# A change to a kernel

A Trainium2 kernel in Tile. Each change is traced through the code before it is run; then its result is given, and at the end why.

## The inputs

From the reference program:

~~~python
kernel_name = 'mk_gnn_ffn_d1_gnn_r16_04af3c'
~~~

The reference program's inputs, by name, type and shape:

~~~text
x: float32 [3125, 256]
src: int32 [100000]
dst: int32 [100000]
edge_type_4: int32 [100000]
L0_gnn_weights: float32 [4, 4, 256, 256]
L0_gnn_roots: float32 [4, 256, 256]
L0_gnn_biases: float32 [4, 256]
L0_gnn_ln_gamma: float32 [4, 256]
L0_gnn_ln_beta: float32 [4, 256]
L0_ffn_gamma: float32 [256]
L0_ffn_beta: float32 [256]
L0_ffn_Wr: float32 [256, 8]
L0_ffn_br: float32 [8]
L0_ffn_W1: float32 [8, 256, 512]
L0_ffn_b1: float32 [8, 512]
L0_ffn_W2: float32 [8, 512, 256]
L0_ffn_b2: float32 [8, 256]
~~~

## The kernel

This version passes the check below. Parts that the changes do not touch are left out, as marked.

~~~python
import math
from contextlib import ExitStack
import concourse.bass as bass
import concourse.tile as tile
from concourse import mybir
from concourse.bass import ds
from concourse.masks import make_identity
from concourse._compat import with_exitstack
F32 = mybir.dt.float32
F16 = mybir.dt.float16
I32 = mybir.dt.int32
U32 = mybir.dt.uint32
# ... lines 13 to 15 left out
AX = mybir.AxisListType
PSUM = bass.MemoryType.PSUM
DRAM = bass.MemoryType.DRAM
P = 128
N, D, E, R, DEPTH = 3125, 256, 100000, 4, 4
NT = (N + P - 1) // P
NROW = NT * P
PAD = NROW - N
NSLOT = (E + P - 1) // P
NEXP, HID = 8, 512
EPS = 1e-5
WIN = 24
SCALE = 64.0
WS, XS, HS = 512.0, 16.0, 4.0
# ... lines 30 to 36 stand in the diff
FS = 16.0
NKEY = R * NT
def expected_dst(k):
    u = min(1.0, k / E)
    return PAD + N * u * u, 2 * N * u * math.sqrt(max(u * (1 - u), 0.0) / E)
def dense_slots():
    for t in range(NSLOT, 0, -2):
        m, s = expected_dst(P * t)
        if m + 6 * s + 2 <= ND:
            return t
T0 = dense_slots()
NPAIR = (NSLOT - T0) // 2
HSB = 4
SOURCES = [*range(NDT, NT - 4), *reversed(range(NDT)), *range(NT - 4, NT)]
LATE = 3
FILL_BY, DENSE_BY, SPARE = 0.78, (1.0, .95, .95, .95), (0, 0.12, 0.12, 0)
GR = 16
NS = P // GR
# ... lines 55 to 60 stand in the diff
    for v in range(PAD, ND):
        u = [E * math.sqrt(min(1.0, (k - PAD) / N)) for k in range(v, v + BWMAX + 1)]
        cum = [k - u[0] for k in u]
        most, least = ([k + d * 6 * math.sqrt(k) for k in cum] for d in (1, -1))
        first = int(u[0] - 6 * math.sqrt(u[0] * (1 - u[0] / E))) // P
        for w in range(1, min(BWMAX, P - v % P) + 1):
            m = max(0, min(-(-(int(most[w]) + GR) // P), T0 + 1 - max(first, 0)))
            runs = []
            for i in range(m):
                a, b = 0, w
# ... lines 71 to 88 left out
NGR = T0 * P // GR
# ... lines 90 to 92 left out
def plan_windows():
    tiles, hi = [], []
    for q in range(NPAIR):
        m, s = expected_dst(P * (T0 + 2 * q))
# ... lines 97 to 102 left out
TILE_OF, SEGW = plan_windows()
OVER = SEGW - P
@with_exitstack
def body(ctx, tc, x, src, dst, etype, gw, groot, gbias, ggam, gbet,
# ... lines 107 to 109 left out
    xds = [dram.tile([NROW, D], F32, name=f"xd{i}") for i in range(DEPTH + 1)]
    tabs = [dram.tile([NROW, 2 * D], F16, name=f"tab{i}") for i in range(DEPTH)]
    const = ctx.enter_context(tc.tile_pool(name="const", bufs=1))
    ident = const.tile([P, P], F32, name="ident")
    make_identity(nc, ident)
    nc.scalar.preload_act_table_set("natural_log_exp_and_others")
    iota_s = const.tile([P, P, HSB], F16, name="iota_s")
    nc.gpsimd.iota(iota_s, pattern=[[1, P], [0, HSB]], base=0, channel_multiplier=0, allow_small_or_imprecise_dtypes=True)
    ones_h = const.tile([P, P], F16, name="ones_h")
    nc.vector.memset(ones_h, 1.0)
    one_f = const.tile([P, P], F32, name="one_f")
    nc.vector.memset(one_f, 1.0)
    inv = const.tile([P, NT, R], F32, name="inv")
    okc = const.tile([P, 5], F32, name="okc")
    rvec = const.tile([P, 2, D], F32, name="rvec")
    nc.sync.dma_start(rvec[:, 0], bass.AP(tensor=fgam.tensor, offset=fgam.offset, ap=[[0, P], [1, D]]))
    nc.sync.dma_start(rvec[:, 1], bass.AP(tensor=fbet.tensor, offset=fbet.offset, ap=[[0, P], [1, D]]))
    wrs = const.tile([P, 2, NEXP], F32, name="wrs")
    nc.sync.dma_start(wrs, wr.rearrange("(k p) e -> p k e", p=P))
    brs = const.tile([P, NEXP], F32, name="brs")
    nc.sync.dma_start(brs, bass.AP(tensor=br.tensor, offset=br.offset, ap=[[0, P], [1, NEXP]]))
    tv = const.tile([P, NT, 8], F32, name="tv")
    ti = const.tile([P, NT, 8], U32, name="ti")
    xtab = dram.tile([NROW, 2 * D], F16, name="xtab")
    badi = const.tile([1, 1], I32, name="badi")
    NSC = 7 * P
    csr = dram.tile([P, NSC], I32, name="csr")
    cdr = dram.tile([2, P, NSC], F32, name="cdr")
    cflat = dram.tile([2, (T0 + 1) * P], F32, name="cflat")
    ctab = dram.tile([NGR + 1, 2, P], F32, name="ctab")
    otab = dram.tile([P, (NPAIR + OB - 1) // OB, R * WIN, HSB], F16, name="otab")
    wtab = dram.tile([P, NEXP, WCOL], F16, name="wtab")
    wsq = const.tile([P, 2, 2 * NEXP], F32, name="wsq")
    want = const.tile([1, 5], F32, name="want")
    wgq = const.tile([P, 2 * (R + 1) * DEPTH], F32, name="wgq")
    ident_h = const.tile([P, P], F16, name="ident_h")
    nc.vector.tensor_copy(ident_h, ident)
    bd = const.tile([P, 4], F32, name="bd")
    def row_bcast(ap, n, p=P):
        return bass.AP(tensor=ap.tensor, offset=ap.offset, ap=[[0, p], [1, n]])
    xres = const.tile([P, NT, D], F32, name="xres")
    order = {}
    def load_x(t, j):
        if j == 0:
            nc.gpsimd.memset(t, 0.0)
        a = PAD if j == 0 else 0
        nc.sync.dma_start(t[a:], x[j * P + a - PAD:(j + 1) * P - PAD, :])
    def layernorm(pool, z, src_ap, tag, gam, bet, twice=False):
# ... lines 158 to 168 left out
        nc.scalar.activation(y, a, AF.Exp, scale=-0.5)
# ... lines 170 to 177 left out
    def load_split(pool, stage, l, into):
        wt = pool.tile([P, 2, R + 1, 2, D], F16, tag="wt", name="wth")
        vec = pool.tile([P, 3, D], F32, tag="vec", name="vec")
        into[l] = wt, vec
        for i, a in enumerate((gbias, ggam, gbet)):
            nc.sync.dma_start(vec[:, i, :], row_bcast(a[l], D))
        for r in (R, *range(R)):
            for h in range(2):
                t = stage.tile([P, D], F32, tag="ex", name="wst")
                nc.sync.dma_start(t, (gw[l, r] if r < R else groot[l])[h * P:(h + 1) * P, :])
                nc.scalar.activation(wt[:, 0, r, h], t, AF.Copy, scale=WG)
# ... lines 189 to 192 left out
    def put_x(y, j, l, to):
        hl = to[:, j]
        order["a"] = nc.scalar.activation(hl[:, :D], y, AF.Copy, scale=SCALE)
        nc.vector.scalar_tensor_tensor(hl[:, D:], y, SCALE, hl[:, :D], op0=ALU.mult, op1=ALU.subtract)
        nc.sync.dma_start(tabs[l][j * P:(j + 1) * P], hl)
    def load_layer(pool, l):
# ... lines 199 to 203 left out
        for i, a in enumerate((gbias, ggam, gbet)):
            nc.scalar.dma_start(vec[:, i, :], row_bcast(a[l], D))
        return wt, vec
    def route_tile(pool, ps, tag, x1, j):
# ... lines 208 to 211 left out
        hl = pool.tile([P, 2 * D], F16, tag="rh", name="hlx", bufs=2)
        nc.scalar.activation(hl[:, :D], xn, AF.Copy, scale=XS)
        nc.vector.scalar_tensor_tensor(hl[:, D:], xn, XS, hl[:, :D], op0=ALU.mult, op1=ALU.subtract)
        nc.sync.dma_start(xtab[j * P:(j + 1) * P], hl)
        pt = ps.tile([P, 2, P], F32, tag=tag, name="ptx")
        for h in range(2):
            nc.tensor.transpose(pt[:, h], xn[:, h * P:(h + 1) * P], ident)
        xT = pool.tile([P, 2, P], F32, tag="rt", name="xTx", bufs=2)
        nc.scalar.activation(xT[:], pt[:], AF.Copy)
# ... lines 221 to 235 left out
    def finish_tile(pool, ps, l, j, agg, wt, vec, isc, between=None, routes=None,
                    xhl=None, to=None, tags=("pt", 1, "po", 2)):
# ... lines 238 to 242 left out
        if l == DEPTH - 1:
# ... lines 244 to 246 left out
        pt = ps.tile([P, 4, P], F32, tag=tags[0], name="pt", bufs=tags[1])
        pr = pt[:, 2:4, :].rearrange("p a b -> p (a b)")
        if xhl is None:
            for h in range(2):
                nc.tensor.transpose(pt[:, h], xt[:, h * P:(h + 1) * P], ident)
            xT = pool.tile([P, 2, P], F32, tag="xT", name="xT")
            nc.scalar.activation(xT[:], pt[:, 0:2], AF.Copy)
        else:
            ph = pt[:, 0:2, :].rearrange("p a b -> p (a b)").bitcast(F16).rearrange("p (a b) -> p a b", b=P)
            for h in range(4):
                i = nc.tensor.transpose(ph[:, h], xhl[:, j, h * P:(h + 1) * P], ident_h)
                in_order("x", i)
                order["x"] = i
            xT = pool.tile([P, 2, 2, P], F16, tag="xT", name="xTs")
            nc.scalar.activation(xT, ph.rearrange("p (a b) n -> p a b n", a=2), AF.Copy)
            got = [agg(r) for r in range(2)]
        po = [ps.tile([P, 2, D], F32, tag=tags[2], name="po", bufs=tags[3]) for _ in range(2)]
        def product(o, lhs, r):
            for h in range(2):
                for k, (a, b) in enumerate(((0, 0), (0, 1), (1, 0))):
# ... lines 267 to 271 left out
        if xhl is None:
# ... lines 273 to 295 left out
        nc.scalar.activation(ex, z, AF.Relu, scale=-1.0)
        nc.scalar.activation(ex, ex, AF.Exp, scale=-1.0)
# ... lines 298 to 302 left out
        if l == DEPTH - 1:
# ... lines 304 to 306 left out
        elif l < DEPTH - 1:
            put_x(y, j, l + 1, to)
        yield
        if l == DEPTH - 1:
            if routes:
                routes[1].append(route_tile(routes[0], ps, "pg", y, j))
            else:
                yield from route_tile(pool, ps, "pt", y, j)
    def count_rows(ps, j, row, scale):
        pc = ps.tile([P, R], F32, tag="pt", name="pc", bufs=1)
        for r in range(R):
            nc.tensor.matmul(pc[:, r:r + 1], row(r), one_f[0:1, 0:1], start=True, stop=True)
        nc.vector.tensor_scalar(inv[:, j, :], pc[:, :], 1.0, scale, op0=ALU.max, op1=ALU.mult)
        nc.vector.reciprocal(inv[:, j, :], inv[:, j, :])
    fast = ctx.enter_context(ExitStack())
    gat = fast.enter_context(tc.tile_pool(name="gat", bufs=1))
    parts = [gat.tile([P, NT, 2 * D], F16, name=f"xhl{i}") for i in range(2)]
    xhl = parts[0]
    code = const.tile([P, NPAIR, 2], F16, name="code")
    gsrc = const.tile([P, NSLOT - T0], I32, name="gsrc")
    offs = const.tile([1, (NPAIR + 2) // 3, 4], U8, name="offs")
    nc.vector.memset(offs, 0.0)
    iota_b = {}
    for w in range(1, BWMAX + 1):
        iota_b[w] = gat.tile([P, NKEY, w], F16, name=f"iota_b{w}")
        nc.gpsimd.iota(iota_b[w], pattern=[[1, NKEY], [NKEY, w]], base=0, channel_multiplier=0,
                       allow_small_or_imprecise_dtypes=True)
    ki = gat.tile([P, NQG], I32, name="ki")
    pv = gat.tile([P, 2, NQG], F32, name="pv")
    with tc.tile_pool(name="prep", bufs=1) as prep, tc.tile_pool(name="pps", bufs=2, space=PSUM) as pps:
# ... lines 337 to 342 left out
        for name, a, pad in (("s", src, 0), ("d", dst, 0), ("r", etype, 200)):
            raw = prep.tile([P, 7, P], I32, tag="raw", name="raw" + name, bufs=3)
# ... lines 345 to 347 left out
            f = (E - k) // P
            nc.scalar.dma_start(raw[:f, G, :], a[k:k + f * P].rearrange("(p e) -> p e", e=P))
            k += f * P
            nc.scalar.dma_start(raw[f:f + 1, G, :E - k], a[k:E].rearrange("(o e) -> o e", o=1))
# ... lines 352 to 360 left out
        for c, d in cuts:
# ... lines 362 to 367 left out
            nc.scalar.activation(y, a, AF.Exp, scale=-0.5)
# ... lines 369 to 373 left out
            for j in range(c, d):
# ... lines 375 to 377 left out
                else:
                    nc.scalar.activation(xall[:, j], xall[:, j], AF.Identity, bias=a[:, j - c:j - c + 1],
                                         scale=b[:, j - c:j - c + 1])
            nc.scalar.activation(xhl[:, c:d, :D], xall[:, c:d], AF.Copy, scale=SCALE)
            nc.vector.scalar_tensor_tensor(xhl[:, c:d, D:], xall[:, c:d], SCALE, xhl[:, c:d, :D],
                                           op0=ALU.mult, op1=ALU.subtract)
            nc.sync.dma_start(tabs[0][c * P:d * P].rearrange("(j p) d -> p j d", p=P), xhl[:, c:d])
        cs_i = prep.tile([P, NSC], I32, name="cs_i")
# ... lines 386 to 394 left out
        for rf, col in zip(rfs, (cs_i, cd, cr)):
            for g in range(0, 7, 4):
                w = min(4, 7 - g)
                pt = pps.tile([P, 4, P], F32, tag="ptr", name="ptr")
                for i in range(w):
                    nc.tensor.transpose(pt[:, i, :], rf[:, g + i, :], ident)
                nc.vector.tensor_copy(col[:, g * P:(g + w) * P], pt[:, :w, :].rearrange("p a b -> p (a b)"))
        nc.vector.tensor_copy(gsrc, cs_i[:, T0:NSLOT])
        sel = prep.tile([P, NS + 1, P], F32, name="sel")
        for i, row in enumerate((*range(GR - 1, P, GR), 0)):
            nc.vector.tensor_copy(sel[:, i], ident[:, row:row + 1].to_broadcast([P, P]))
        cds = cd[:, T0:NSLOT].rearrange("p (q two) -> p q two", two=2)
# ... lines 407 to 412 left out
        nc.vector.tensor_scalar(off, off, 0.0, float(SEGW - WIN), op0=ALU.max, op1=ALU.min)
# ... lines 414 to 418 left out
        nc.vector.scalar_tensor_tensor(code, cr[:, T0:NSLOT].rearrange("p (q two) -> p q two", two=2), float(WIN), rel,
                                       op0=ALU.mult, op1=ALU.add)
        ct = prep.tile([P, 2, 4, P], F32, name="ct")
        cb = prep.tile([P, 2, 4, P], I32, name="cb")
        nc.vector.tensor_copy(cb[:, 0], rfs[0][:, :4])
        nc.vector.tensor_scalar(cb[:, 1], cb[:, 0], 7, None, op0=ALU.arith_shift_right)
        nc.vector.tensor_scalar(cb[:, 0], cb[:, 0], P - 1, None, op0=ALU.bitwise_and)
# ... lines 426 to 428 left out
        f = T0 // P
        padrow = prep.tile([1, 2 * P], F32, name="padrow")
        nc.vector.memset(padrow, -1.0)
        for a in range(2):
            cf = cflat[a]
            nc.scalar.dma_start(cf[0:f * P * P].rearrange("(g p e) -> p g e", p=P, e=P), ct[:, a, :f])
            nc.scalar.dma_start(cf[f * P * P:T0 * P].rearrange("(p e) -> p e", e=P), ct[:T0 - f * P, a, f])
            nc.scalar.dma_start(cf[T0 * P:(T0 + 1) * P].rearrange("(o e) -> o e", o=1), padrow[:, :P])
# ... lines 437 to 447 left out
        for i in range(NS):
            pb = pps.tile([P, 512], F32, tag="pb", name="pb")
            nc.tensor.matmul(pb[:, :T0], sel[:, i], cd[:, :T0], start=True, stop=True)
            for g in range(NBG):
                junk = prep.tile([P, T0], F16, tag="junk", name="junk", bufs=2)
                nc.vector.tensor_scalar(junk, pb[:, :T0], bv[:, g:g + 1], 0.0, op0=ALU.is_lt, op1=ALU.add,
                                        accum_out=kq[:, g, i:i + 1])
        ks = prep.tile([P, NBG], F32, name="ks")
        nc.vector.tensor_reduce(ks, kq, axis=AX.X, op=ALU.add)
        pk = pps.tile([P, NQG], F32, tag="pb", name="pk")
        eqs = []
        for g in range(NBG):
            eq = prep.tile([P, NQG * P], F32, tag="eq", name="eq", bufs=NBG)
            nc.vector.tensor_scalar(eq, pbr, bid[:, g:g + 1], None, op0=ALU.is_equal)
# ... lines 462 to 470 left out
        last = E - (NSLOT - 1) * P
# ... lines 472 to 477 left out
        nc.vector.tensor_reduce(nok[:, 0:1], okf[:, :2 * NPAIR - 1], axis=AX.X, op=ALU.add)
        nc.vector.tensor_copy(nok[:last, 1:2], okf[:last, 2 * NPAIR - 1:])
        nc.vector.tensor_reduce(okc[:, 0:1], nok, axis=AX.X, op=ALU.add)
        gb = prep.tile([P, 2, DEPTH * D], F32, name="gb")
        nc.sync.dma_start(gb[:, 0], row_bcast(ggam, DEPTH * D))
        nc.sync.dma_start(gb[:, 1], row_bcast(gbet, DEPTH * D))
        nc.vector.scalar_tensor_tensor(gb, gb, -1.0, gb, op0=ALU.mult, op1=ALU.max)
        mx = prep.tile([P, 2, DEPTH], F32, name="mx")
        nc.vector.tensor_reduce(mx, gb.rearrange("p a (l d) -> p a l d", d=D), axis=AX.X, op=ALU.max)
        nc.vector.tensor_reduce(bd[:, 0:2], mx, axis=AX.X, op=ALU.add)
        nc.vector.scalar_tensor_tensor(bd[:, 2:3], bd[:, 0:1], 16.0, bd[:, 1:2], op0=ALU.mult, op1=ALU.add)
        nc.vector.tensor_scalar(bd[:, 2:3], bd[:, 2:3], 17.0 + DEPTH, None, op0=ALU.add)
        nc.vector.tensor_scalar(okc[:, 1:2], bd[:, 2:3], BOUND, None, op0=ALU.is_lt)
        nc.sync.dma_start(csr, cs_i)
        nc.sync.dma_start(cdr[0], cd)
        nc.sync.dma_start(cdr[1], cr)
    big = fast.enter_context(tc.tile_pool(name="big", bufs=1))
    adjd = dram.tile([NDT, P, R, NT * P], F8, name="adjd")
    cntd = big.tile([P, NDT, R], F32, name="cntd")
    both = big.tile([P, 2, R, P], F32, name="both")
    cntb = big.tile([P, R], F32, name="cntb")
    with tc.tile_pool(name="fw", bufs=2) as fw, \
            tc.tile_pool(name="gb", bufs=11) as gbp, tc.tile_pool(name="seg", bufs=2) as segp, \
            tc.tile_pool(name="fps", bufs=2, space=PSUM) as fps:
        LOOK = 3
        adds = []
        weights = {}
        early = {}
        filled = [False] * NDT
# ... lines 507 to 515 stand in the diff
                    g = q // P
                    qr = aux.tile([P, 2, P], F32, tag="qr", name="qr", bufs=2)
                    nc.gpsimd.indirect_dma_start(
                        out=qr.rearrange("p a e -> p (a e)"), out_offset=None,
                        in_=ctab.rearrange("g a e -> g (a e)"),
                        in_offset=bass.IndirectOffsetOnAxis(ap=ki[:, g:g + 1], axis=0))
                    nc.vector.tensor_scalar(qr[:, 1], qr[:, 1], pv[:, 0, g:g + 1], None, op0=ALU.subtract)
                    pt = fps.tile([P, 2, P], F32, tag="pt", name="pt", bufs=1)
                    for k in range(2):
                        nc.tensor.transpose(pt[:, k, :], qr[:, k, :], ident)
                    qh = aux.tile([P, P], F16, tag="qh", name="qh", bufs=1)
# ... lines 527 to 539 stand in the diff
                m = len(runs)
                j, k = divmod(start, P)
                if k + w == P:
                    cnts[j] = aux.tile([P, NKEY, P], F8, tag="cnts", name="cnts", bufs=3)
                    if j == 0:
                        nc.scalar.activation(cnts[0][:, :, :PAD], iota_b[1].to_broadcast([P, NKEY, PAD]), AF.Copy,
                                             scale=0.0, saturate=False)
                cols = cnts[j][:, :, k:k + w]
                if m == 0:
                    nc.scalar.activation(cols, iota_b[w], AF.Copy, scale=0.0, saturate=False)
                    continue
                pa = fps.tile([P, NKEY, w], F32, tag="pd", name="pa", bufs=3)
                for i, (a, b) in enumerate(runs):
                    while made is None or made < min(q + AHEAD, NQ - 1):
                        made = 0 if made is None else made + 1
                        one_hots(made)
                    nc.tensor.matmul(pa[:, :, a:b], *ahead.pop(q), start=i == 0, stop=i == m - 1)
# ... lines 557 to 559 left out
                nc.scalar.activation(cols, pa, AF.Copy, scale=FS, saturate=False)
# ... lines 561 to 564 left out
        def count_dense(j):
            pc = fps.tile([P, R], F32, tag="pt", name="pc", bufs=1)
            for r in range(R):
                for s in range(NT):
                    nc.tensor.matmul(pc[:, r:r + 1], cnts[j][:, r * NT + s], ones_h[:, 0:1],
                                     start=s == 0, stop=s == NT - 1)
            nc.vector.tensor_scalar(cntd[:, j, :], pc, 1.0 / FS, None, op0=ALU.mult)
            if j == NDT - 1:
                nc.vector.tensor_add(inv[:, j, :], cntd[:, j, :], cntb)
            else:
                nc.vector.tensor_copy(inv[:, j, :], cntd[:, j, :])
            nc.vector.tensor_scalar(inv[:, j, :], inv[:, j, :], 1.0, SCALE, op0=ALU.max, op1=ALU.mult)
            nc.vector.reciprocal(inv[:, j, :], inv[:, j, :])
        def dense_tiles(aux, adjp, xhl, j, w, keep, known):
            ag = aux.tile([P, R, 2, 2, w * P], F16, tag="ag", name="ags")
            keep.append(ag)
            step = 2 // w
            def counts(r, s):
                return given[r][:, :, s, :] if given else cnts[j][:, r * NT + s]
            given = None if j in cnts else early.pop(j, None) or load_group(adjp, j, w)
            def products(pd, r, r0, h, these):
                for i, s in enumerate(these):
                    for part in range(2):
                        c = part * D + h * P
                        nc.tensor.matmul(pd[:, r - r0, h], xhl[:, s, c:c + P], counts(r, s),
                                         start=s == SOURCES[0] and part == 0, stop=s == SOURCES[-1] and part == 1)
                    if i % 5 == 4 or i == len(these) - 1:
                        yield w * (i % 5 + 1) / 5
            begun = {}
            if w == 2 and j + w == NDT:
                for r in range(3):
                    begun[r] = fps.tile([P, step, 2, w * P], F32, tag="pd", name="pd", bufs=3)
                    yield from products(begun[r], r, r, 0, SOURCES[:-LATE])
                yield "begun"
            for r0 in range(0, R, step):
                pd = begun.get(r0) or fps.tile([P, step, 2, w * P], F32, tag="pd", name="pd", bufs=3)
                for r in range(r0, r0 + step):
                    for h in range(2):
                        yield from products(pd, r, r0, h, SOURCES[-LATE:] if r0 in begun and h == 0 else SOURCES)
                if j + w == NDT:
                    while not known:
                        yield None
                    for r in range(r0, r0 + step):
                        part = pd[:, r - r0, :, (w - 1) * P:]
                        nc.vector.tensor_add(part, part, both[:, :, r])
                hi, lo = (ag[:, r0:r0 + step, a] for a in range(2))
                nc.scalar.activation(hi, pd, AF.Copy, scale=AG / (SCALE * FS))
                nc.vector.scalar_tensor_tensor(lo, pd, AG / (SCALE * FS), hi, op0=ALU.mult, op1=ALU.subtract)
        def weight_chunk(aux, i):
            e, c = divmod(i, 4)
            t = aux.tile([P, 512], F32, tag="bgt", name="bgt")
# ... lines 616 to 621 left out
            o = aux.tile([P, 1024], F16, tag="bgo", name="bgo")
            o4 = o.rearrange("p (k s c) -> p k s c", s=2, k=1 if c < 2 else 2)
            nc.scalar.activation(o4[:, :, 0], t3, AF.Copy, scale=WS)
# ... lines 625 to 628 left out
        def load_group(pool, j, w):
            given = {}
            for r in range(R):
                given[r] = pool.tile([P, 2, NT, P], F8, tag="adj", name="adj", bufs=ABUFS)[:, :w]
                nc.sync.dma_start(given[r].rearrange("p j s d -> p j (s d)"),
                                  adjd[j:j + w, :, r].rearrange("j p e -> p j e"))
            return given
        def drain(w):
            while w:
                for _ in w.pop(0):
                    pass
        def layer(l, aux, wl, adjp):
# ... lines 641 to 643 left out
            more = load_split(wl, fw, l + 1, weights) if 0 < l < DEPTH - 1 else iter(())
            xhl, nxt = parts[l % 2], parts[1 - l % 2]
            work = []
            routes = []
            boundary = []
            held = {}
            wide = 2 if l else 1
            def stage_a(q):
                g2, o2 = [], []
                if q % OB == 0:
                    oo = held["o"] = gbp.tile([P, R * WIN, HSB], F16, tag="oo", name="oo", bufs=OBUFS)
                    if l:
                        nc.sync.dma_start(oo, otab[:, q // OB])
                    else:
# ... lines 658 to 660 left out
                        nc.vector.tensor_tensor(
                            oo[:, :, :w], iota_s[:, :R * WIN, :w],
                            code[:, q:q + w // 2].rearrange("p q two -> p (q two)")[:, None, :].to_broadcast([P, R * WIN, w]),
                            op=ALU.is_equal)
                        nc.sync.dma_start(otab[:, q // OB], oo)
                oo = held["o"]
                for i in range(2):
                    g = gbp.tile([P, 2 * D], F16, tag="g", name="g")
                    nc.gpsimd.indirect_dma_start(
                        out=g, out_offset=None, in_=tabs[l],
                        in_offset=bass.IndirectOffsetOnAxis(ap=gsrc[:, 2 * q + i:2 * q + i + 1], axis=0))
# ... lines 672 to 674 left out
            def stage_b(q, seg):
                g2, o2 = held.pop(q)
                m = 3 if l == 0 else 2
                pg = fps.tile([P, m, R * WIN], F32, tag="pg", name="pg", bufs=2)
# ... lines 679 to 686 left out
                if q % 3 == 0:
                    with ExitStack() as behind:
                        if len(adds) >= 4:
                            behind.enter_context(tc.issue_after(adds[-4].ins))
                        held["v"] = nc.vector.value_load(offs[0:1, q // 3].bitcast(I32), min_val=0, max_val=2**24 - 1)
                v = held["v"]
                v = (v % 256, v // 256 % 256, v // 65536)[q % 3]
                v = nc.s_assert_within(v, min_val=0, max_val=SEGW - WIN,
                                       skip_runtime_bounds_check_because="places are cut to this range")
                d = seg[:, :, :, ds(v, WIN)]
                adds.append(nc.vector.tensor_add(d, d, pg.rearrange("p h (r w) -> p h r w", r=R)))
            def finish(j, agg):
                tags = {"tags": ("pg", 2, "pd", 3)} if j == NT - 1 else {}
                return finish_tile(fw, fps, l, j, agg, wt, vec, inv, more_fill if l == 0 else None,
                                   (aux, routes) if l == DEPTH - 1 else None, xhl, nxt, **tags)
            def dense_all():
                for top in range(NDT, 0, -wide):
                    w = min(wide, top)
                    j = top - w
                    while l == 0 and not filled[j]:
                        yield None
                    keep = []
                    for c in dense_tiles(aux, adjp, xhl, j, w, keep, boundary):
                        yield c
                    if l == 0:
                        count_dense(j)
                        yield 1
                    ag = keep[0]
                    for k in reversed(range(w)):
                        part = ag[..., k * P:(k + 1) * P]
                        for i, _ in enumerate(finish(j + k, lambda r, o=part: lambda h, a: o[:, r, a, h])):
                            yield 6 if i == 1 else 0
            def next_counts(j, cseg):
                if j < NDT:
                    pc = fps.tile([P, R], F32, tag="pt", name="pc", bufs=1)
                    for r in range(R):
                        nc.tensor.matmul(pc[:, r:r + 1], cseg[0:1, r, :P], one_f[0:1, 0:1], start=True, stop=True)
                    nc.vector.tensor_copy(cntb, pc)
                else:
                    count_rows(fps, j, lambda r: cseg[0:1, r, :P], SCALE)
            def from_seg(j, t):
                if j < NDT:
                    nc.scalar.activation(both, t[:, :2, :, :P], AF.Copy, scale=FS)
                    boundary.append(j)
                else:
                    def parts(r):
                        sh = aux.tile([P, 2, 2, P], F16, tag="sh", name="sh", bufs=2)
                        nc.scalar.activation(sh[:, 0], t[:, :2, r, :P], AF.Copy, scale=AG / SCALE)
# ... lines 735 to 737 left out
                    for i, _ in enumerate(finish(j, parts)):
# ... lines 739 to 751 left out
            fill = fill_blocks(aux) if l == 0 else iter(())
            seg = None
            cur = TILE_OF[0] - 1
            rate = (NDT * (R * 2 * 5 + (l == 0)) - (30 - 6 * LATE / 5 if l else 0) + 6 * NT) / (NPAIR * DENSE_BY[l])
# ... lines 756 to 768 left out
            for q in range(NPAIR + LOOK):
# ... lines 770 to 773 left out
                    continue
                while cur < TILE_OF[b]:
                    cur += 1
                    old = seg
                    drain(work)
                    if old is not None:
                        if l == 0:
                            next_counts(cur - 1, old[:, 2])
                        work.append(from_seg(cur - 1, old))
                    seg = segp.tile([P, 2 if l else 3, R, SEGW], F32, tag="seg", name="seg")
# ... lines 784 to 790 stand in the diff
                for _ in range(2):
                    if work:
                        c = next(work[0], None)
                        if c is None:
                            work.pop(0)
                        else:
                            due -= c
                if q >= NPAIR // 2 and q % 4 == 0:
                    next(more, None)
                fdue[0] = advance(fill, fdue[0] + frate)
                due = advance(dense, due + rate)
                bdue += SPARE[l]
                while bdue >= 1 and spare:
                    fn, i = spare.pop(0)
                    with tc.issue_after(order["a"].ins):
                        fn(aux, i)
# ... lines 807 to 809 left out
            if 0 < l < DEPTH - 1:
                early[NDT - 2] = load_group(adjp, NDT - 2, 2)
            while l == DEPTH - 1 and spare:
                fn, i = spare.pop(0)
                fn(aux, i)
            if l == 0:
                next_counts(cur, seg[:, 2])
            work.append(from_seg(cur, seg))
            drain(work)
            while routes:
                step_routes(len(routes))
        with tc.tile_pool(name="wl0", bufs=1) as wl, tc.tile_pool(name="aux", bufs=1) as aux:
            layer(0, aux, wl, None)
        with tc.tile_pool(name="wl", bufs=2) as wl, tc.tile_pool(name="adj", bufs=1) as adjp:
            for l in range(1, DEPTH):
                with tc.tile_pool(name="aux", bufs=1) as aux:
                    layer(l, aux, wl, adjp)
        mxs = big.tile([P, 1], F32, name="mxs")
        nc.vector.tensor_reduce(okc[:, 2:3], cntd, axis=AX.XY, op=ALU.add)
        nc.vector.tensor_reduce(bd[:, 3:4], inv, axis=AX.XY, op=ALU.min)
        nc.vector.tensor_scalar(okc[:, 3:4], bd[:, 3:4], 65000.0 * SCALE / AG, bd[:, 2:3], op0=ALU.mult, op1=ALU.is_gt)
        nc.vector.tensor_reduce(mxs, wgq, axis=AX.X, op=ALU.add)
        nc.vector.tensor_scalar(okc[:, 4:5], mxs, (64000.0 / WG) ** 2, None, op0=ALU.is_lt)
        pc = fps.tile([1, 5], F32, tag="pt", name="pcb", bufs=1)
        nc.tensor.matmul(pc, one_f[:, 0:1], okc, start=True, stop=True)
        for i, v in enumerate((E - T0 * P, P, T0 * P, P, P)):
            nc.vector.memset(want[:, i:i + 1], float(v))
        nc.vector.tensor_tensor(want, pc, want, op=ALU.not_equal)
    fast.close()
    few = ctx.enter_context(tc.tile_pool(name="few", bufs=1))
    wall = few.tile([P, NEXP, WCOL], F16, name="wall")
    b1s = few.tile([P, NEXP, 4], F32, name="b1s")
    b2s = few.tile([P, NEXP, D], F32, name="b2s")
    nc.sync.dma_start(b1s, b1.rearrange("e (k p) -> p e k", p=P))
    nc.sync.dma_start(b2s, bass.AP(tensor=b2.tensor, offset=b2.offset, ap=[[0, P], [D, NEXP], [1, D]]))
    for e in range(NEXP):
        nc.sync.dma_start(wall[:, e], wtab[:, e])
    NSL = (2 * N + NEXP * (P - 1)) // P
    with tc.tile_pool(name="rt", bufs=1) as rt, tc.tile_pool(name="fe", bufs=2) as fe, \
            tc.tile_pool(name="feps", bufs=2, space=PSUM) as ps:
        y2 = dram.tile([2 * NROW + NSL * P, D], F32, name="y2")
# ... lines 851 to 855 left out
        i_s = rt.tile([P, NSL, NEXP], F32, name="i_s")
        nc.gpsimd.iota(i_s, pattern=[[1, NSL], [0, NEXP]], base=0, channel_multiplier=0, allow_small_or_imprecise_dtypes=True)
        NK = (2 * NT + HSB - 1) // HSB
        dhi = rt.tile([P, NK * HSB], F16, name="dhi")
# ... lines 860 to 862 left out
        i_sh = rt.tile([P, NSL, HSB], F16, name="i_sh")
        nc.gpsimd.iota(i_sh, pattern=[[1, NSL], [0, HSB]], base=0, channel_multiplier=0, allow_small_or_imprecise_dtypes=True)
        pf = rt.tile([P, 2, NK * HSB], F16, name="pf")
        nc.gpsimd.memset(pf, -1.0)
        prow = rt.tile([P, NSL], F32, name="prow")
        nc.gpsimd.iota(prow, pattern=[[P, NSL]], base=2 * NROW + 1, channel_multiplier=1, allow_small_or_imprecise_dtypes=True)
        tri = rt.tile([P, P], F16, name="tri")
# ... lines 870 to 877 left out
        mk = rt.tile([P, 3, NEXP, NT], F16, name="mk")
        for c in range(2):
            nc.vector.tensor_tensor(mk[:, c], i_e, idf[:, c, None, :].to_broadcast([P, NEXP, NT]), op=ALU.is_equal)
        nc.vector.tensor_add(mk[:, 2], mk[:, 0], mk[:, 1])
        pp = ps.tile([P, 2, NEXP, NT], F32, tag="pt", name="pp")
# ... lines 883 to 891 left out
        ni = rt.tile([P, NEXP], I32, name="ni")
# ... lines 893 to 905 left out
        pc = rt.tile([P, 2, NT], F32, name="pc2")
        for c in range(2):
            nc.vector.tensor_mul(fl[:, c], mk[:, c], pos)
            nc.vector.tensor_reduce(pc[:, c], fl[:, c].rearrange("p e t -> p t e"), axis=AX.X, op=ALU.add)
        pi = rt.tile([P, 3, 2, NT], I32, name="pi")
        nc.vector.tensor_copy(pi[:, 0], pc)
        nc.vector.tensor_scalar(pi[:, 1], pi[:, 0], P - 1, None, op0=ALU.bitwise_and)
# ... lines 913 to 915 left out
        se = rt.tile([1, NSL, NEXP], F32, name="se")
        sx = rt.tile([1, NSL], F32, name="sx")
        sxi = rt.tile([1, NSL], I32, name="sxi")
        nc.vector.tensor_tensor(se, i_s[0:1], nf[0:1, 2, None, :].to_broadcast([1, NSL, NEXP]), op=ALU.is_ge)
        nc.vector.tensor_reduce(sx, se, axis=AX.X, op=ALU.add)
        nc.vector.tensor_scalar(sx, sx, float(NEXP - 1), None, op0=ALU.min)
        nc.vector.tensor_copy(sxi, sx)
        pvx = ps.tile([P, 2, NSL], F32, tag="py", name="pvx")
        for g0 in range(0, NK, 4):
            w = min(4, NK - g0)
            both4 = fe.tile([P, 4, P + 2 * NSL, HSB], F16, tag="yt", name="ohv", bufs=YB)
# ... lines 927 to 930 left out
            nc.vector.tensor_tensor(ov[:, 1, :w], i_sh[:, None].to_broadcast([P, w, NSL, HSB]), all4(pf[:, 1], NSL),
                                    op=ALU.is_equal)
            nc.vector.tensor_tensor(oh[:, :w], iota_s[:, None].to_broadcast([P, w, P, HSB]), all4(pf[:, 0], P),
                                    op=ALU.is_equal)
            nc.vector.tensor_tensor(ov[:, 0, :w], ov[:, 1, :w], all4(dhi, NSL), op=ALU.mult)
# ... lines 936 to 939 left out
        pv1 = rt.tile([P, NSL], F32, name="pv1")
        nc.vector.tensor_copy(pv1, pvx[:, 0])
        nc.vector.tensor_add(pv1, pv1, pvx[:, 1])
        tk = rt.tile([P, 3, NSL], F32, name="tk")
        tki = rt.tile([P, 2, NSL], I32, name="tki")
        nc.vector.scalar_tensor_tensor(tk[:, 0], pv1, 0.0, prow, op0=ALU.is_equal, op1=ALU.mult)
        nc.vector.scalar_tensor_tensor(tk[:, 0], pv1, -1.0, tk[:, 0], op0=ALU.add, op1=ALU.add)
        nc.vector.tensor_scalar(tk[:, 0], tk[:, 0], float(2 * NROW + NSL * P - 1), None, op0=ALU.min)
# ... lines 948 to 954 left out
        def hidden(s):
            xg = fe.tile([P, 2, 2, P], F16, tag="xg", name="xg", bufs=4)
            nc.gpsimd.indirect_dma_start(out=xg.rearrange("p a h f -> p (a h f)"), out_offset=None, in_=xtab,
                                         in_offset=bass.IndirectOffsetOnAxis(ap=tki[:, 0, s:s + 1], axis=0))
            e = nc.vector.value_load(sxi[0:1, s:s + 1], min_val=0, max_val=NEXP - 1)
            ws = fe.tile([P, WCOL], F16, tag="ws", name="ws", bufs=WB)
            nc.vector.tensor_copy(ws, wall[:, ds(e, 1), :].rearrange("p o c -> p (o c)"))
            bs = fe.tile([P, 4], F32, tag="bs", name="bs", bufs=3)
# ... lines 963 to 965 left out
            px = ps.tile([P, 2, 2, P], F16, tag="pt", name="px")
            for a in range(2):
                for h in range(2):
                    nc.tensor.transpose(px[:, a, h], xg[:, a, h], ident_h)
            xT = fe.tile([P, 2, 2, P], F16, tag="xTh", name="xTh", bufs=3)
            nc.scalar.activation(xT, px, AF.Copy)
            ph = ps.tile([P, 4, P], F32, tag="ph", name="ph", bufs=3)
            hf = fe.tile([P, 4, P], F32, tag="hf", name="hf", bufs=3)
            for k in range(4):
                for h in range(2):
                    for i, (a, b) in enumerate(((0, 0), (0, 1), (1, 0))):
                        nc.tensor.matmul(ph[:, k], w1v[:, h, a, k * P:(k + 1) * P], xT[:, b, h],
                                         start=h + i == 0, stop=h + i == 3)
            for k in range(4):
                nc.scalar.activation(hf[:, k], ph[:, k], AF.Gelu, bias=bs[:, k:k + 1], scale=1.0 / (WS * XS))
            hh = fe.tile([P, 2, 4, P], F16, tag="hh", name="hh", bufs=3)
            nc.scalar.activation(hh[:, 0], hf, AF.Copy, scale=HS)
            nc.vector.scalar_tensor_tensor(hh[:, 1], hf, HS, hh[:, 0], op0=ALU.mult, op1=ALU.subtract)
            return e, w2v, hh
        def output(s, e, w2v, hh):
            py = ps.tile([P, D], F32, tag="py", name="py")
            for k in range(4):
                for i, (a, b) in enumerate(((0, 0), (0, 1), (1, 0))):
                    nc.tensor.matmul(py, hh[:, a, k], w2v[:, k, b], start=k + i == 0, stop=k + i == 5)
            ys = fe.tile([P, D], F32, tag="ys", name="ys", bufs=3)
            nc.vector.scalar_tensor_tensor(ys, py, 1.0 / (WS * HS), b2s[:, ds(e, 1), :].rearrange("p o c -> p (o c)"),
                                           op0=ALU.mult, op1=ALU.add)
            st = nc.gpsimd.indirect_dma_start(out=y2, out_offset=bass.IndirectOffsetOnAxis(ap=tki[:, 1, s:s + 1], axis=0),
                                              in_=ys, in_offset=None)
            tc.declare_no_dep(st.ins, group="y2", reason="other rows")
            tc.add_to_no_dep_group("y2", st.ins)
            scat.append(st)
        xall = xres
        ahead = []
        for s in range(NSL + 1):
            if s < NSL:
                ahead.append((s,) + hidden(s))
            if s:
                output(*ahead.pop(0))
        fence = nc.vector.memset(rt.tile([1, 1], F32, name="fence"), 0.0)
        def behind(ins, first):
            tc.add_manual_dep(ins.ins, first.ins.name,
                              mybir.DependencyInfo(mybir.DependencyClass.Sync, mybir.DependencyReason.DATA),
                              reason="all rows are there")
        for st in scat:
            behind(fence, st)
        for c in range(0, NT, YC):
            yt = fe.tile([P, 2, YC, D], F32, tag="yt", name="yt", bufs=YB)
            w = min(YC, NT - c)
            if c == 0:
# ... lines 1016 to 1032 left out
        nc.vector.tensor_reduce(fq[:, 0:2], wsq[:, 0:2], axis=AX.X, op=ALU.add)
        b1q = rt.tile([P, NEXP, 4], F32, name="b1q")
        nc.vector.tensor_mul(b1q, b1s, b1s)
        nc.vector.tensor_reduce(fq[:, 2:3], b1q, axis=AX.XY, op=ALU.add)
        pq = ps.tile([1, 3], F32, tag="pt", name="pq")
# ... lines 1038 to 1041 left out
        nc.vector.tensor_reduce(fb[:, 0:2], ga, axis=AX.X, op=ALU.max)
# ... lines 1043 to 1050 left out
        nc.vector.tensor_reduce(fr[:, 0:1], fb[:, 4:8], axis=AX.X, op=ALU.add)
# ... lines 1052 to 1054 left out
        nc.vector.tensor_reduce(fr[:, 1:2], want, axis=AX.X, op=ALU.max)
        nc.vector.tensor_tensor(badi, fr[:, 0:1], fr[:, 1:2], op=ALU.max)
    flag = nc.values_load(badi[0:1, 0:1], min_val=0, max_val=1)
    with tc.If(flag > 0):
        general(tc, x, xds, csr, cdr, inv, one_f, load_x, layernorm, load_layer, finish_tile, count_rows)
        general_experts(tc, xds[DEPTH], rvec, tv, ti, ident, w1, b1, w2, b2, layernorm, out)
def general(tc, x, xds, csr, cdr, inv, one_f, load_x, layernorm, load_layer, finish_tile, count_rows):
    nc = tc.nc
    with tc.tile_pool(name="sl", bufs=1) as sl, tc.tile_pool(name="sw", bufs=2) as sw, \
            tc.tile_pool(name="sps", bufs=1, space=PSUM) as ps:
        iota_f = sl.tile([P, R * P], F32, name="iota_f")
        nc.gpsimd.iota(iota_f, pattern=[[1, R * P]], base=0, channel_multiplier=0, allow_small_or_imprecise_dtypes=True)
        cs_i = sl.tile([P, csr.shape[1]], I32, name="cs_i")
# ... lines 1068 to 1078 left out
        for l in range(DEPTH):
            wt, vec = load_layer(sl, l)
            for j in range(NT):
# ... lines 1082 to 1086 left out
                with tc.For_i(0, NSLOT, 1) as t:
                    col = sw.tile([P, 3], F32, tag="col", name="col")
                    ix = sw.tile([P, 1], I32, tag="ix", name="ix")
# ... lines 1090 to 1093 left out
                    nc.gpsimd.indirect_dma_start(out=g, out_offset=None, in_=xds[l],
                                                 in_offset=bass.IndirectOffsetOnAxis(ap=ix, axis=0))
# ... lines 1096 to 1101 left out
                    nc.vector.tensor_scalar(o, iota_f, col[:, 0:1], None, op0=ALU.is_equal)
# ... lines 1103 to 1116 left out
def general_experts(tc, x1d, rvec, tv, ti, ident, w1, b1, w2, b2, layernorm, out):
    nc = tc.nc
    with tc.tile_pool(name="gew", bufs=1) as gw, tc.tile_pool(name="ge", bufs=2) as ge, \
            tc.tile_pool(name="geps", bufs=2, space=PSUM) as ps:
# ... lines 1121 to 1124 left out
        for e in range(NEXP):
# ... lines 1126 to 1131 left out
            for j in range(NT):
# ... lines 1133 to 1136 left out
                pt = ps.tile([P, 2, P], F32, tag="pt", name="pt")
                for h in range(2):
                    nc.tensor.transpose(pt[:, h], xn[:, h * P:(h + 1) * P], ident)
                xT = ge.tile([P, 2, P], F32, tag="xT", name="xT")
                nc.vector.tensor_copy(xT[:], pt[:])
# ... lines 1142 to 1150 left out
                for c in range(2):
                    nc.vector.tensor_scalar(wf[:, c], i8, tf[:, c:c + 1], dw[:, 2 + c:3 + c],
                                            op0=ALU.is_equal, op1=ALU.mult)
                nc.vector.tensor_add(wf[:, 0], wf[:, 0], wf[:, 1])
                ph = ps.tile([P, 4, P], F32, tag="ph", name="ph")
                hs = ge.tile([P, 4, P], F32, tag="hs", name="hs")
                for k in range(4):
# ... lines 1158 to 1160 left out
                    nc.scalar.activation(hs[:, k], ph[:, k], AF.Gelu, bias=b1s[:, e, k:k + 1])
                py = ps.tile([P, D], F32, tag="py", name="py")
                for k in range(4):
                    nc.tensor.matmul(py, hs[:, k], w2s[:, k, :], start=k == 0, stop=k == 3)
# ... lines 1165 to 1188 left out
def arrays_of(inputs):
# ... lines 1190 to 1198 left out
    for q, (b, k) in enumerate(FILL):
# ... lines 1200 to 1209 left out
~~~

## The check

Each version is built for the chip and then run in the instruction-level simulator with its race detector on. The run must end, and the outputs must be finite and agree with the reference within bounds. A version can fail by a data race, a semaphore race, a deadlock, NaN or inf, wrong values, a read of memory that it has not written, or a refusal by the build. The simulator fills memory that was never written with NaN and refuses most reads of bytes that still belong to an earlier tile. Tile gives a tile its slot at its first write; tiles of one tag take their slots in the order in which the code first writes them, while other ready work may be reordered; a deadlock over slots is found when the kernel is built.

## Change 1, to the kernel above

~~~diff
--- before.py
+++ after.py
@@ -30,7 +30,7 @@
 WCOL = 4 * HID + 8 * D
 BOUND = 60000.0 / SCALE
 F8 = mybir.dt.float8e4
-NDT = 10
+NDT = 9
 ND = NDT * P
 BWMAX = 5
 WG, AG = 128.0, 0.5
@@ -55,6 +55,7 @@
 ABUFS = 4
 OB, OBUFS = HSB // 2, 3
 YC, YB, WB = 5, 3, 3
+ACT_RUNS = 6
 AHEAD = 6
 def plan_blocks():
     best = {PAD: (0.0, None)}
@@ -507,9 +508,9 @@
         cnts = {}
         def fill_blocks(aux):
             ahead = {}
-            made = qc = qh = hs = None
+            made = qc = qn = qh = hs = None
             def one_hots(q):
-                nonlocal qc, qh, hs
+                nonlocal qc, qn, qh, hs
                 a, b = RUNS[q]
                 w = b - a
                 if q % P == 0:
@@ -527,13 +528,19 @@
                     nc.scalar.activation(qh, pt[:, 0], AF.Copy)
                     qc = aux.tile([P, P], F32, tag="qc", name="qc", bufs=1)
                     nc.scalar.activation(qc, pt[:, 1], AF.Copy)
+                    qn = aux.tile([P, P], F32, tag="qn", name="qn", bufs=1)
+                    nc.scalar.activation(qn, pt[:, 1], AF.Copy, scale=-1.0)
                 if q % HSB == 0:
                     hs = aux.tile([P, P, HSB], F16, tag="o", name="hs", bufs=2 + -(-AHEAD // HSB))
                     nc.vector.tensor_tensor(hs, iota_s, qh[:, None, q % P:q % P + HSB].to_broadcast([P, P, HSB]),
                                             op=ALU.is_equal)
                 hk = aux.tile([P, NKEY, w], F16, tag="hk", name="hk", bufs=AHEAD + 2)
-                nc.vector.tensor_scalar(hk, iota_b[w], qc[:, q % P:q % P + 1], None,
-                                        op0=ALU.is_equal)
+                if q % ACT_RUNS == 1:
+                    nc.scalar.activation(hk, iota_b[w], AF.Abs, bias=qn[:, q % P:q % P + 1])
+                    nc.scalar.activation(hk, hk, AF.Relu, bias=1.0, scale=-1.0)
+                else:
+                    nc.vector.tensor_scalar(hk, iota_b[w], qc[:, q % P:q % P + 1], None,
+                                            op0=ALU.is_equal)
                 ahead[q] = hs[:, :, q % HSB], hk
             q = 0
             for start, w, runs in reversed(BLOCKS):
@@ -784,7 +791,10 @@
                     if old is None:
                         nc.gpsimd.memset(seg[..., :SEGW], 0.0)
                     else:
-                        nc.vector.tensor_copy(seg[..., :OVER], old[..., P:SEGW])
+                        if l:
+                            nc.vector.tensor_copy(seg[..., :OVER], old[..., P:SEGW])
+                        else:
+                            nc.scalar.activation(seg[..., :OVER], old[..., P:SEGW], AF.Copy)
                         nc.scalar.memzero(seg[..., OVER:SEGW])
                 stage_b(b, seg)
                 step_routes(2)
~~~

### Trace

1. Hunks in order.
 (a) `NDT = 9` (was 10): ND = 1152, so T0, NPAIR, SOURCES, plan tables, `adjd`, `cntd`, `otab`, `ctab` change size.
 (b) `ACT_RUNS = 6`, a constant.
 (c) `qn` joins the nonlocals.
 (d) A new tile `qn`, [P, P] F32, tag "qn", bufs=1, in aux: ACT writes it from PSUM `pt[:, 1]` with scale -1.
 (e) For `q % ACT_RUNS == 1`, `hk` (F16) is made by two activations, Abs then Relu in place, instead of the DVE is_equal.
 (f) At l == 0 the overlap copy of `seg` moves from DVE to ACT.

2. Hunk (a), the slot split. `dense_slots` needs m + 6s + 2 <= 1152. At t = 450, u = 0.576: m = 75 + 1036.8 = 1111.8, s is about 5.63, sum about 1147.5, accepted. At t = 452, u = 0.57856: about 1121 + 33.8 + 2 = 1157, refused. So T0 = 450 and NPAIR = (782 - 450) / 2 = 166. In the passing version T0 = 476 and NPAIR = 153.
 The staging copies use f = 450 // 128 = 3 and `ct[:T0 - f * P, a, f]` with 66 partitions; 384 + 66 = 450. NGR = 450 * 8 = 3600. `pb[:, :T0]` uses 450 of 512 columns, one bank. These fit.

3. Does an odd NDT break the two-wide loop? For l >= 1, `range(9, 0, -2)` gives 9, 7, 5, 3, 1; w = 2, 2, 2, 2, 1; j = 7, 5, 3, 1, 0. On the last trip step = 2, and `pd` is [P, 2, 2, 128] F32, 2048 bytes, one bank. `load_group` slices `[:, :w]` to one tile and reads `adjd[0:1]`; `counts` reads `given[r][:, :, s, :]`, 128 columns for N = 128. `ag` is [P, R, 2, 2, 128], the same form l = 0 uses throughout. The `early` key is NDT - 2 = 7, which is the first j. All tiles 8..0 are covered once.

4. Does the boundary tile still meet the first sparse window? First sparse dst lies near 1111.8 - 34 = 1078, tile 8 = NDT - 1. By this estimate `cur` reaches 8 first, `next_counts(8)` writes `cntb`, and `from_seg(8, ...)` writes `both` and appends to `boundary`. `while not known` makes the dense generator hold its reads of `both` until then, and `count_dense(8)` follows it. `plan_windows` is partly left out, so its exact places are not checked. SOURCES is 9..20, 8..0, 21..24: 25 sources, each once.

5. Index limits: `offs` holds (166 + 2) // 3 = 56 words, last q // 3 = 55. `otab` has 83 groups, last q // OB = 82. Column q of `gsrc` ends at 331 of 332. No overrun.

6. Hunks (c) and (d). `qn` is written at every q % P == 0, before any q % 6 == 1 within the group, beside `qc`. ACT may read PSUM. The old slot is reused after 128 runs; Tile orders the readers. Growth is 512 bytes plus small constants; the aux total cannot be formed from the printed lines.

7. Hunk (e), legality. A [P, 1] F32 bias is an operand of ACTIVATE. The Trainium skill's page on activation LUTs states that abs and relu are in every set, so no table switch. In-place Relu on `hk` depends on Abs through the tile; Tile tracks it. For integers, relu(1 - |i - key|) is 1 exactly at equality and 0 elsewhere, provided |i - key| survives F16. Rounding above 2048 leaves it large, so the result still is 0.

8. Can the F16 store overflow? `hk` is F16, largest finite value 65504. The bias is -(key - base), where line `nc.vector.tensor_scalar(qr[:, 1], qr[:, 1], pv[:, 0, g:g + 1], None, op0=ALU.subtract)` makes key - base. `iota_b` runs over `[[1, NKEY], [NKEY, w]]` with NKEY = 100, so a key is in units of 100 per destination, and the base for a block starting at v must be about 100 * v.
 For a true edge of the run or a near neighbour, the difference is a few destinations, hundreds to low thousands: finite.

9. Padding is different. `nc.vector.memset(padrow, -1.0)` goes to `cf[T0 * P:(T0 + 1) * P]` for both a. `ctab` has NGR + 1 rows, whose last can only describe edges from T0 * P on: pad, -1. After the subtraction its key is -1 - 100 * v. For v = 1140 this is about -114001, and Abs gives about 114001 to 114500, above 65504. Any v of 655 or more overflows.

10. Is a pad row really read? The sel/is_lt loop counts 16-edge groups whose last dst is below v, up to 8 * 450 = 3600 = NGR. The 57600 dense edges end near dst 1112 (6 sigma: 1146). Take v = 1140: mean start 1e5 * sqrt(1065 / 3125) = 58378, less 6 * 156 gives 57442, first = 448, so m may reach 451 - 448 = 3: runs are planned. Yet nearly all inputs have every dense dst below 1140, the count is 3600 and the gather takes row 3600, all -1. Similar blocks lie from about 1115 up to about 1148.
 The clipping of `ki` and the filling of `pv` stand in left-out lines; the printed shapes leave no other row past the edges.

11. Are such runs among q % 6 == 1? `for start, w, runs in reversed(BLOCKS)` starts with q = 0, so the lowest q values belong to the highest blocks. q = 1, and probably q = 7, fall in blocks above 1112. Even a run that begins just before the end of the dense edges has pad entries in its tail. So the Abs of q = 1 stores inf on pad lanes. The old is_equal compared in fp32 and stored only 0 or 1, so magnitude never mattered.

12. Does the inf heal? Relu(1 - inf) is Relu(-inf), whose natural result is 0, and the product would be right. But inf has then stood in `hk` between two instructions. The kernel itself treats F16 range as real: `BOUND = 60000.0 / SCALE` and the 65000 test. No `saturate` argument stands on the Abs line.

13. Hunk (f). `old[..., P:SEGW]` and `seg[..., :OVER]` have equal shape, both F32 SBUF; Copy keeps F32 values. `memzero` on the same queue touches the disjoint columns OVER..SEGW. The following DVE add on `seg` depends on both through Tile. This closes on `nc.scalar.memzero(seg[..., OVER:SEGW])`.

14. Weighing. The tiling change to 9 holds in the printed lines, no unordered access was found, and the final values would likely be right. The fault met first is the Abs intermediate: about 114000 into F16 on pad lanes at q = 1, on every schedule. The forecast is inf on the way; the doubt is that the inf vanishes in the next activation, and that lines 462 to 470 are not printed.

Verdict before the run: it produces NaN or inf (chance of passing: 30 in 100).

### Result

The version produced NaN or inf.

~~~text
NonfiniteError: hk_616 has 64000 nonfinite elements, 100%
~~~

## Trying a fix

Steps 9 to 12 found this fault: `hk_616` is the F16 output of Abs. Its 64000 elements are 128 lanes times NKEY 100 times a likely w of 5, so 100% means every lane was a pad. The repair must bound `qn` before Abs, without another tile.

~~~diff
--- before.py
+++ after.py
@@ -530,5 +530,5 @@
                     nc.scalar.activation(qc, pt[:, 1], AF.Copy)
                     qn = aux.tile([P, P], F32, tag="qn", name="qn", bufs=1)
-                    nc.scalar.activation(qn, pt[:, 1], AF.Copy, scale=-1.0)
+                    nc.vector.tensor_scalar(qn, pt[:, 1], -1.0, 30000.0, op0=ALU.mult, op1=ALU.min)
                 if q % HSB == 0:
                     hs = aux.tile([P, P, HSB], F16, tag="o", name="hs", bufs=2 + -(-AHEAD // HSB))
~~~

A pad's bias is now 30000, so Abs stays at or below 30499 and Relu gives 0. A matching key needs a bias from -499 to 0, which the minimum leaves exact. VectorE may read PSUM, and no tile grows. Large positive key differences are not bounded, but sorted edges keep them small. A fault hidden by the early stop, such as one from NDT 9, remains the main doubt. Chance of passing: 77 in 100.

The patched version passed the check.

The run confirms that bounding `qn` from above removes the nonfinite Abs output; the patched version was not run on a chip. The patch cures the fault and keeps the ACT one-hots, though the write of `qn` moves to VectorE. "100% means every lane was a pad" is too strong: it means that every element was nonfinite, and the pads rest on left-out lines. The w called likely is exactly 5. Large positive keys stay unbounded at the same line.

## Why change 1 failed

The deciding rule is the F16 range: an intermediate stored in `hk` must itself be finite, whatever the next activation would make of it. It comes from the dtype and the check. Before the change `op0=ALU.is_equal` stored only 0 or 1, so a key's size never mattered. Chip harm is unclear: by arithmetic Relu(1 - inf) is the right 0, and the Trainium skill's page on activation LUTs states that an infinite input is replaced by a constant of the function, so the outcome rests on relu's constant.

The trace in hindsight. The verdict before the run was right. Steps 9 to 11 decided it; that the far key is the pad key and that the run is q = 1 stay inferred. Recounted, 114001 to 114500 holds, as do T0 = 450, NPAIR = 166 and the 25 sources.

Step 10 is false in "m may reach 451 - 448 = 3": for v = 1140 and w = 5 the count of edges is 137, plus 70 for 6 sigma, plus 16, so the other cap gives 2; runs are still planned. Step 1 is false in listing `SOURCES` among what changes size: it has 25 entries for NDT = 10 and for NDT = 9, and only its order changes.

The result settles step 12's doubt: a passing inf is refused even if Relu would remove it. Steps 9 and 10 leaned on unprinted lines for base and clipping, and step 11 on a guess for q = 7. The message's number does not give q. The patched version's pass also bears out steps 3 to 6 and 13 as far as this check reaches: the rest of the change hid no second fault there.

To carry over. When a compare that stores 0 or 1 is replaced by arithmetic with a narrow stored intermediate, keep that intermediate within its dtype's range over sentinel and pad inputs too, not only over the values that matter to the result.
